# Patch embedding, rotary attention and top-4 expert mixture over 64 images

A Trainium2 kernel in raw Bass, and a series of changes to it. Each change is traced through the code, then its result is given.

The kernel embeds 64 images as 1024 tokens in eight tiles of 128, runs attention within each image, then a router and eight gated experts whose weighted outputs are summed in yacc and added to h. Each compute engine walks one list from stages() (the tensor engine a slightly reordered copy), takes expert steps 0 to 7 there, and runs the remaining steps in a Fori loop followed by an unrolled tail. Four PSUM banks form a ring: the tensor engine counts filled jobs on ready, and the reader of a bank counts releases on that bank's free semaphore. The scalar engine makes high parts and activations, gpsimd makes low parts and small elementwise work, and the vector engine does statistics, routing and accumulation. Semaphore counts order the engines against one another, and link orders dependent instructions within the vector and gpsimd queues.

## The inputs

The reference program's inputs, by name, type and shape:

~~~text
x: float32 [64, 3, 64, 64]
L0_tok_W: float32 [256, 768]
L0_tok_b: float32 [256]
L0_tok_pos_emb: float32 [16, 256]
L0_attn_w_in: float32 [768, 256]
L0_attn_w_out: float32 [256, 256]
L0_attn_ln_gamma: float32 [256]
L0_attn_ln_beta: float32 [256]
L0_ffn_router_weight: float32 [8, 256]
L0_ffn_router_bias: float32 [8]
L0_ffn_gate_up_proj: float32 [8, 1024, 256]
L0_ffn_gate_up_proj_bias: float32 [8, 1024]
L0_ffn_down_proj: float32 [8, 256, 512]
L0_ffn_down_proj_bias: float32 [8, 256]
~~~

## The kernel

This version passes the check below. Parts that the changes do not touch are left out, as marked.

~~~python
from contextlib import ExitStack
import numpy as np
import concourse.bass as bass
from concourse import mybir
P = 128
ALU = mybir.AluOpType
ACT = mybir.ActivationFunctionType
AX = mybir.AxisListType.X
F32 = mybir.dt.float32
F32R = mybir.dt.float32r
BF16 = mybir.dt.bfloat16
IMAGES, CH, IMG, PS = 64, 3, 64, 16
GRID = IMG // PS
SEQ = GRID * GRID
TOK = IMAGES * SEQ
NT = TOK // P
HALF = TOK // 2
TPH = NT // 2
D = 256
DK = D // P
FEAT = CH * PS * PS
FK = FEAT // P
HEADS, DH = 16, 16
SCALE = 1.0 / 4.0
EXPERTS, INNER, TOPK = 8, 512, 4
IC = INNER // P
ALPHA, LIMIT = 1.702, 7.0
EPS = 1e-5
QKV = 5 * D
GU = DK * 2 * INNER
WCOLS = GU + IC * D
WROW = WCOLS + 2 * IC
PIECE = 512
PIECES = WCOLS // PIECE
GU_PIECES = GU // PIECE
C_ID, C_MASK, C_EVEN, C_ODD, C_COS, C_SIN, C_TRI = 0, 128, 160, 161, 162, 178, 194
C_COLS = C_TRI + EXPERTS * EXPERTS
def stages():
    def turn(t):
        return [("norm1", t), ("x1T", t)]
    def chunk(half, c, what):
        return [(kind, (half, c)) for kind in what]
    def values(half):
        return [("v", t) for t in range(half * TPH, half * TPH + TPH)]
    qq, kk = ("q", "qs"), ("k", "ks")
    order = [("tok", 0), ("tok", 1), ("norm1", 0), ("tok", 2), ("wsplit", 0), ("norm1", 1), ("x1T", 0), ("tok", 3),
             ("norm1", 2), ("x1T", 1), ("wsplit", 1), ("tok", 4), ("norm1", 3), ("x1T", 2), ("tok", 5), ("x1T", 3)]
    for c in range(DK):
        order += chunk(0, c, qq + kk)
    while_weights = {0: values(0) + turn(4), 1: [("tok", 7)] + turn(6), 2: chunk(1, 0, qq), 3: chunk(1, 0, kk),
                     4: values(1), 5: [("logits", 0), ("split", 1)], 6: [("router", 0), ("split", 4)],
                     7: [("cTf", 0), ("cT", 0)]}
    before_mix = {0: [("tok", 6)] + turn(5), 1: turn(7), 2: chunk(1, 1, qq), 3: chunk(1, 1, kk), 4: [("split", 0)],
                  5: [("lgT", 0), ("split", 2), ("split", 3)], 6: [("split", 5)]}
    for t in range(NT):
        order += [("scores", t)]
        if t >= 2:
            order += [("spread3", t - 2)]
        if t >= 1:
            order += [("yT", t - 1)]
        if t >= 2:
            order += [("norm3", t - 2)]
        order += [("mask", t)]
        if t >= 2:
            order += [("x2T", t - 2)]
        order += while_weights.get(t, [])
        if t >= 1:
            order += [("proj", t - 1)]
        order += [("den", t)] + before_mix.get(t, [])
        if t >= 1:
            order += [("norm2", t - 1)]
        order += [("mix", t)]
    last = NT - 1
    order += [("spread3", last - 1), ("yT", last), ("norm3", last - 1), ("step", 0), ("proj", last),
              ("x2T", last - 1), ("step", 1), ("norm2", last), ("step", 2), ("spread3", last), ("norm3", last),
              ("step", 3), ("x2T", last), ("logits", 1), ("step", 4), ("lgT", 1), ("router", 1), ("cTf", 1), ("cT", 1),
              ("step", 5), ("share1", 0), ("step", 6), ("step", 7)]
    return order
def tensor_stages(order):
    late = [("cTf", 1), ("cT", 1)]
    order = [s for s in order if s not in late]
    at = order.index(("step", 5)) + 1
    return order[:at] + late + order[at:]
RELEASES = {"tok": 1, "x1T": 1, "q": 2, "qs": 1, "k": 2, "ks": 1, "v": 1, "yT": 1, "proj": 1, "x2T": 1, "logits": 1,
            "lgT": 1, "cT": 1, "cTf": 1, "mix": 4, "out": 1}
RING = 4
LAG = 3
def build(nc, A_x, A_wtok, A_tokb, A_pos, A_wqkv, A_wo, A_gamma, A_beta, A_rw, A_rb, A_wffn, A_bdown, A_const,
          A_sel, out):
    order = stages()
    pe_order = tensor_stages(order)
    sums = [s for s in order if s[0] in ("qs", "ks")]
# ... lines 93 to 98 left out
    def put(job, used):
        place[job] = used
        before[job] = {b: total[b] for b in used}
        for b in used:
            total[b] += RELEASES[job[0]] // len(used)
        through[job] = {b: total[b] for b in used}
# ... lines 105 to 115 left out
    with ExitStack() as ctx:
        def sb(name, shape, dt=F32):
            return ctx.enter_context(nc.sbuf_tensor(name, shape, dt))
        def sem(name):
            return ctx.enter_context(nc.semaphore(name))
        banks = [ctx.enter_context(nc.psum_tensor(f"bank{i}", [P, 512], F32)) for i in range(RING)]
        scores = ctx.enter_context(nc.psum_tensor("scores", [P, 4, 512], F32))
# ... lines 123 to 193 left out
        wtok_in, const_in, rows_in, wqkv_in, small_in = (sem(n) for n in ("wtok_in", "const_in", "rows_in",
                                                                         "wqkv_in", "small_in"))
        patch_in = [sem(f"patch_in{i}") for i in range(4)]
        raw_in = [sem(f"raw_in{i}") for i in range(2)]
        ready = sem("ring_ready")
        free = [sem(f"ring_free{i}") for i in range(RING)]
        chain, pchain, cz_ready = sem("dve_chain"), sem("pool_chain"), sem("cz_ready")
        wqh_ready, rwh_ready, rwl_ready = sem("wqh_ready"), sem("rwh_ready"), sem("rwl_ready")
        wql_ready = [sem(f"wql_ready{i}") for i in range(DK)]
        share_ready, zeroed = sem("share_ready"), sem("zeroed")
        identb_ready = sem("identb_ready")
        var_ready = [sem(f"var_ready{i}") for i in range(3)]
        rstd_ready = [sem(f"rstd_ready{i}") for i in range(3)]
        x1_ready, xhi_ready, x2_ready, x2hi_ready = sem("x1_ready"), sem("xhi_ready"), sem("x2_ready"), sem("x2hi_ready")
        roped = sem("roped")
        scored, exped, p_ready, den_ready = sem("scored"), sem("exped"), sem("p_ready"), sem("den_ready")
        plain_ready, zn_ready, h1_ready = sem("plain_ready"), sem("zn_ready"), sem("h1_ready")
        lsub_ready, ex_ready = sem("lsub_ready"), sem("ex_ready")
        comb_ready, parts_ready = sem("comb_ready"), sem("parts_ready")
        whi_ready, wlo_ready, bias_ready = sem("whi_ready"), sem("wlo_ready"), sem("bias_ready")
        gu_ready, gate_done, up_done, tanh_done = sem("gu_ready"), sem("gate_done"), sem("up_done"), sem("tanh_done")
        s_done, m_done, a_done = sem("s_done"), sem("m_done"), sem("a_done")
        ah_ready, al_ready, down_done, y_added = sem("ah_ready"), sem("al_ready"), sem("down_done"), sem("y_added")
        out_done = sem("out_done")
        def bank(job):
            return banks[place[job][0]]
        def arrived(eng, job):
            eng.wait_ge(ready, number[job] + 1)
        def freed(job):
            return free[place[job][0]]
        def taken(eng, job):
            for b in place[job]:
                eng.wait_ge(free[b], through[job][b])
        block = ctx.enter_context(nc.Block())
        @block.sync
        def _(sp):
# ... lines 230 to 238 left out
            for dst, src in ((rw, A_rw), (gamma, A_gamma.partition_broadcast(P)), (beta, A_beta.partition_broadcast(P)),
                             (rb, A_rb.partition_broadcast(P)), (wo, A_wo), (bdown, A_bdown), (sel, A_sel)):
                sp.dma_start(dst[:], src).then_inc(small_in, 16)
            for t in range(4, NT):
                arrived(sp, ("tok", t - 4))
# ... lines 244 to 246 left out
            for k in range(DK):
                sp.wait_ge(wql_ready[k], 1)
            sp.wait_ge(scored, TPH)
            sp.dma_start(raw[1][:], A_wffn[1]).then_inc(raw_in[1], 16)
            with sp.Fori(1, EXPERTS // 2) as it:
# ... lines 252 to 255 left out
            for t in range(NT):
                taken(sp, ("out", t))
                sp.dma_start(out[t * P:(t + 1) * P, :], h[:, t]).then_inc(out_done, 16)
            sp.wait_ge(out_done, 16 * NT)
        PER = 2 * 2 * IC
        LAST = EXPERTS // 2 - 1
        FIRST = sum(kind == "step" for kind, _ in order)
        def loop(eng, step, output):
            with eng.Fori(0, LAST) as it:
                for p in range(FIRST, FIRST + PER):
                    step(it, p)
            for p in range(FIRST, PER + IC):
                step(LAST, p)
                if p >= PER:
                    output(p - PER)
            for t in range(IC, NT):
                output(t)
        def no_output(t):
            pass
        def beyond(it, p):
            return isinstance(it, int) and (it == LAST and p >= PER or it == 0 and p < 0)
        def begins(it, p, slots):
            return isinstance(it, int) and it == 0 and p < slots
        def split_piece(it, p):
            k = p % (2 * IC) - 2
            if k < 0 or isinstance(it, int) and it == LAST and p >= 2 * IC:
                return None
            return it * 2 + p // (2 * IC) + 1, (p // (2 * IC) + 1) % 2, k
        @block.tensor
        def _(pe):
            def claim(job):
                for b in place[job]:
                    if before[job][b]:
                        pe.wait_ge(free[b], before[job][b])
            def split_product(dst, wh, wl, xhi, xlo, first, last):
                nc.tensor.matmul(dst, wh, xhi, start=first, stop=False)
                nc.tensor.matmul(dst, wh, xlo, start=False, stop=False)
                return nc.tensor.matmul(dst, wl, xhi, start=False, stop=last)
# ... lines 294 to 331 left out
            def share(it, unit):
                half = unit % 2
                if not begins(it, unit, 2):
                    pe.wait_ge(a_done, it * PER + (unit - 1) * IC)
                nc.tensor.matmul(share_ps[half][:], sel[:, bass.ds(it * 2 + unit // 2, 1)].rearrange("p e n -> p (e n)"),
                                 cT[:, half * HALF:(half + 1) * HALF], start=True, stop=True).then_inc(share_ready, 1)
            def step(it, p):
                if not beyond(it, p):
                    gate_up(it, p)
                if p % IC == 2 and p > IC and not beyond(it, p + IC):
                    share(it, p // IC + 1)
                if not beyond(it, p - LAG):
                    down(it, p - LAG)
            def output(t):
                job = ("out", t)
                claim(job)
                if t == 0:
                    pe.wait_ge(a_done, EXPERTS * 2 * IC - IC)
                    pe.wait_ge(y_added, EXPERTS * 2 * DK - DK)
                if t == TPH:
                    pe.wait_ge(a_done, EXPERTS * 2 * IC)
                    pe.wait_ge(y_added, EXPERTS * 2 * DK)
                for c in range(DK):
                    last = nc.tensor.transpose(bank(job)[:, c * P:(c + 1) * P], yacc[:, c, t * P:(t + 1) * P], ident)
                last.then_inc(ready, 1)
            for kind, at in pe_order:
# ... lines 358 to 404 left out
                elif kind == "scores":
                    half, i0 = at // TPH, at % TPH * P
                    if at % TPH == 0:
                        for c in range(DK):
                            taken(pe, ("q", (half, c)))
                            taken(pe, ("k", (half, c)))
                        pe.wait_ge(roped, 4 * (half + 1))
                    if at >= 1:
                        pe.wait_ge(exped, at)
                    for c in range(DK):
                        for j in range(4):
                            for i in range(4):
                                rows = slice(32 * i, 32 * i + 32)
                                cols = slice(i0 + 32 * j, i0 + 32 * j + 32)
                                dst = scores[32 * j:32 * j + 32, i, c * 64:c * 64 + 64]
                                nc.tensor.matmul(dst, kr[rows, c, cols], qz[half][rows, c, :, cols],
                                                 start=True, stop=True)
                                dst = scores[32 * j:32 * j + 32, i, 128 + c * 64:128 + c * 64 + 64]
                                last = nc.tensor.matmul(dst, qn[half][rows, c, cols], kz[half][rows, c, :, cols],
                                                        start=True, stop=True)
                    last.then_inc(scored, 1)
                elif kind == "mix":
                    pe.wait_ge(p_ready, at + 1)
                    taken(pe, ("v", at))
                    for i in range(4):
                        for cs in range(4):
                            head = (cs // 2) * 8 + i * 2 + cs % 2
                            for j in range(4):
                                rows = slice(32 * j, 32 * j + 32)
# ... lines 434 to 464 left out
                elif kind == "cT":
                    pe.wait_ge(parts_ready, at + 1)
                    if at == 0:
                        pe.wait_ge(identb_ready, 1)
                    for i in range(TPH):
                        last = nc.tensor.transpose(bank(job)[:].bitcast(BF16)[0:3 * EXPERTS, i * P:(i + 1) * P],
                                                   parts[:, at * TPH + i].rearrange("p a b -> p (a b)"), identb[:])
                    last.then_inc(ready, 1)
                elif kind == "cTf":
                    pe.wait_ge(comb_ready, at + 1)
                    for i in range(TPH):
                        last = nc.tensor.transpose(bank(job)[0:EXPERTS, i * P:(i + 1) * P],
                                                   comb[:, at * TPH + i], ident)
                    last.then_inc(ready, 1)
                elif kind == "share1":
                    taken(pe, ("cT", 1))
                    pe.wait_ge(free[3], experts_from[3])
                    share(0, 1)
                elif kind == "step":
                    if at == 0:
                        pe.wait_ge(exped, NT)
                        taken(pe, ("cT", 0))
                        pe.wait_ge(cz_ready, 1)
# ... lines 488 to 495 left out
        def _(act_eng):
            def split_high(slot, k):
                nc.scalar.copy(whi[slot][:, k * PIECE:(k + 1) * PIECE],
                               raw[slot][:, k * PIECE:(k + 1) * PIECE]).then_inc(whi_ready, 1)
            def step(it, p):
                n, s = it * PER + p, p % 2
                if not beyond(it, p):
                    act_eng.wait_ge(gate_done, n + 1)
                    if not begins(it, p, 2):
                        act_eng.wait_ge(s_done, n - 1)
                    nc.scalar.activation(tanh[:, s], gate[:, s], ACT.Tanh, scale=ALPHA / 2).then_inc(tanh_done, 1)
                if not beyond(it, p - 1):
                    act_eng.wait_ge(a_done, n)
                    if not begins(it, p - 1, 4):
                        act_eng.wait_ge(down_done, n - 4)
                    nc.scalar.copy(ah[:, (p - 1) % 4], act[:, 1 - s]).then_inc(ah_ready, 1)
                piece = split_piece(it, p)
                if piece:
                    expert, slot, k = piece
                    if k == 0:
                        act_eng.wait_ge(raw_in[slot], (it + (p // (2 * IC) + 1) // 2) * 16 + 16)
                        if not begins(it, p, 2 * IC):
                            act_eng.wait_ge(gu_ready, (expert - 1) * (2 * IC * 2))
                    if k == GU_PIECES and not begins(it, p, 2 * IC):
                        act_eng.wait_ge(down_done, (expert - 1) * (2 * IC))
                    split_high(slot, k)
            for kind, at in order:
                job = (kind, at)
                if kind == "wsplit":
                    if at == 0:
                        act_eng.wait_ge(wqkv_in, 16)
                    nc.scalar.copy(wqh[:, at], raw[1][:, at * QKV:(at + 1) * QKV]).then_inc(wqh_ready, 1)
                elif kind in ("x1T", "x2T"):
                    arrived(act_eng, job)
                    nc.scalar.copy(xh[:, :, at * P:(at + 1) * P],
                                   bank(job)[:, 0:D].rearrange("p (c n) -> p c n", c=DK))\
                        .then_inc(xhi_ready if kind == "x1T" else x2hi_ready, 1)
                elif kind == "q":
                    half, c = at
                    arrived(act_eng, job)
                    nc.scalar.copy(qn[half][:, c], bank(job)[:]).then_inc(freed(job), 1)
                elif kind == "k":
                    half, c = at
                    arrived(act_eng, job)
                    if c == 0 and half == 0:
                        act_eng.wait_ge(const_in, 16)
                    nc.scalar.activation(kz[half][:, c, 0], bank(job)[:], ACT.Copy, scale=even)
                    nc.scalar.activation(kz[half][:, c, 1], bank(job)[:], ACT.Copy, scale=odd)\
                        .then_inc(freed(job), 1)
                elif kind == "v":
                    arrived(act_eng, job)
                    if at == TPH:
                        arrived(act_eng, ("mix", TPH - 1))
                    nc.scalar.copy(v[:, at % TPH], bank(job)[:, 0:D]).then_inc(freed(job), 1)
                elif kind == "scores":
                    act_eng.wait_ge(scored, at + 1)
                    if at >= 2:
                        act_eng.wait_ge(p_ready, at - 1)
                        act_eng.wait_ge(den_ready, at - 1)
                    nc.scalar.activation(e_sb[:, at % 2], scores[:, :, 0:256].rearrange("p i (y n) -> p i y n", y=2),
                                         ACT.Exp, scale=SCALE).then_inc(exped, 1)
                elif kind == "yT":
# ... lines 558 to 560 left out
                    nc.scalar.copy(yt[:, at % 2], bank(job)[:, 0:D].rearrange("p (c n) -> p c n", c=DK))\
                        .then_inc(freed(job), 1)
                elif kind == "split":
                    if at == 0:
                        act_eng.wait_ge(const_in, 16)
                        nc.scalar.copy(identb[:], ident).then_inc(identb_ready, 1)
                        act_eng.wait_ge(small_in, 16 * 7)
                        nc.scalar.copy(rwh[:], rw[:]).then_inc(rwh_ready, 1)
                        act_eng.wait_ge(raw_in[0], 16)
                    split_high(0, at)
                elif kind == "logits":
                    arrived(act_eng, job)
                    nc.scalar.copy(lgT[at], bank(job)[0:EXPERTS, :]).then_inc(freed(job), 1)
                elif kind == "router":
                    act_eng.wait_ge(lsub_ready, at + 1)
                    tiles = slice(at * TPH, (at + 1) * TPH)
                    nc.scalar.activation(ex[:, tiles], ex[:, tiles], ACT.Exp).then_inc(ex_ready, 1)
                elif kind == "cTf":
                    arrived(act_eng, job)
                    nc.scalar.copy(cTf[at], bank(job)[0:EXPERTS, :]).then_inc(freed(job), 1)
                elif kind == "cT":
                    arrived(act_eng, job)
                    act_eng.wait_ge(cz_ready, 1)
                    nc.scalar.copy(cT[0:3 * EXPERTS, at * HALF:(at + 1) * HALF],
                                   bank(job)[:].bitcast(BF16)[0:3 * EXPERTS, 0:HALF]).then_inc(freed(job), 1)
                elif kind == "step":
                    step(0, at)
            loop(act_eng, step, no_output)
        @block.gpsimd
        def _(pool):
            links = [0]
            def link(ins):
                links[0] += 1
                ins.then_inc(pchain, 1)
                pool.wait_ge(pchain, links[0])
            def split_low(slot, k):
                cols = slice(k * PIECE, (k + 1) * PIECE)
                nc.gpsimd.tensor_tensor(wlo[slot][:, cols], raw[slot][:, cols], whi[slot][:, cols].bitcast(F32),
                                        ALU.subtract).then_inc(wlo_ready, 1)
            def split_bias(slot):
                nc.gpsimd.tensor_tensor(bias[slot][:], raw[slot][:, WCOLS:WROW], offset[:], ALU.add)\
                    .then_inc(bias_ready, 1)
            def root(i, t):
                pool.wait_ge(var_ready[i], t + 1)
                nc.gpsimd.tensor_tensor(rstd[:, i, t], ve[:, i, t], power[:], ALU.pow).then_inc(rstd_ready[i], 1)
            def step(it, p):
                n = it * PER + p
                piece = split_piece(it, p)
                if piece:
                    expert, slot, k = piece
                    pool.wait_ge(whi_ready, expert * PIECES + k + 1)
                    if k == 0:
                        if not begins(it, p, 2 * IC):
                            pool.wait_ge(up_done, (expert - 1) * (2 * IC))
                        split_bias(slot)
                    split_low(slot, k)
                if not beyond(it, p - 1):
                    pool.wait_ge(ah_ready, n)
                    nc.gpsimd.tensor_tensor(al[:, (p - 1) % 4], act[:, (p - 1) % 2], ah[:, (p - 1) % 4].bitcast(F32),
                                            ALU.subtract).then_inc(al_ready, 1)
            nc.gpsimd.memset(power[:], -0.5)
            nc.gpsimd.memset(offset[:, 0:IC], 0.0)
            link(nc.gpsimd.memset(offset[:, IC:2 * IC], 1.0))
            nc.gpsimd.memset(cT[:], 0.0).then_inc(cz_ready, 1)
            for kind, at in order:
                if kind == "tok":
                    root(0, at)
                elif kind == "wsplit" and at == 0:
                    pool.wait_ge(wqh_ready, at + 1)
                    nc.gpsimd.tensor_tensor(wql[:, at], raw[1][:, at * QKV:(at + 1) * QKV], wqh[:, at].bitcast(F32),
                                            ALU.subtract).then_inc(wql_ready[at], 1)
                elif kind in ("qs", "ks"):
# ... lines 633 to 636 left out
                    if half and kind == "ks" and c == 0:
                        pool.wait_ge(scored, TPH)
                    if kind == "qs":
                        link(nc.gpsimd.tensor_tensor(ropec[:, b], ropec[:, b], ropes[:, b], ALU.add))
# ... lines 641 to 643 left out
                    else:
                        nc.gpsimd.tensor_tensor(kr[:, c], ropec[:, b], ropes[:, b], ALU.add).then_inc(roped, 1)
                elif kind == "mask":
                    pool.wait_ge(exped, at + 1)
                    if at == 0:
                        pool.wait_ge(const_in, 16)
                    plain = e_sb[:, at % 2, :, 1].rearrange("p i (g n) -> p i g n", n=32)
                    same = const[:, C_MASK:C_MASK + 32].unsqueeze(1).unsqueeze(1).broadcast_to([P, 4, 4, 32])
                    nc.gpsimd.tensor_tensor(plain, plain, same, ALU.mult).then_inc(plain_ready, 1)
                elif kind == "proj":
                    root(1, at)
                elif kind == "norm2":
                    pool.wait_ge(zn_ready, at + 1)
                    link(nc.gpsimd.tensor_tensor(z[:, at % 2], z[:, at % 2], gamma[:], ALU.mult))
                    link(nc.gpsimd.tensor_tensor(z[:, at % 2], z[:, at % 2], beta[:], ALU.add))
                    nc.gpsimd.tensor_tensor(h[:, at], h[:, at], z[:, at % 2], ALU.add).then_inc(h1_ready, 1)
                elif kind == "spread3":
                    root(2, at)
                elif kind == "split":
                    if at == 0:
                        pool.wait_ge(rwh_ready, 1)
                        nc.gpsimd.tensor_tensor(rwl[:], rw[:], rwh[:].bitcast(F32), ALU.subtract)\
                            .then_inc(rwl_ready, 1)
                        pool.wait_ge(raw_in[0], 16)
                        split_bias(0)
                    pool.wait_ge(whi_ready, at + 1)
                    split_low(0, at)
                elif kind == "step":
                    if at == 0:
                        pool.wait_ge(scored, NT)
                        nc.gpsimd.memset(yacc[:], 0.0).then_inc(zeroed, 1)
                    step(0, at)
            loop(pool, step, no_output)
        @block.vector
        def _(dve):
            links = [0]
            def link(ins):
                links[0] += 1
                ins.then_inc(chain, 1)
                dve.wait_ge(chain, links[0])
            def spread(i, t, src):
                link(nc.vector.bn_stats(stat[:, i, t], src))
                link(nc.vector.bn_aggr(mv[:, i, t], stat[:, i, t]))
                nc.vector.tensor_scalar(ve[:, i, t], mv[:, i, t, 1:2], EPS, None, ALU.add).then_inc(var_ready[i], 1)
            def normal(i, t, dst, src):
                dve.wait_ge(rstd_ready[i], t + 1)
                return nc.vector.tensor_scalar(dst, src, mv[:, i, t, 0:1], rstd[:, i, t], ALU.subtract, ALU.mult)
            def table(col):
                return const[:, col:col + SEQ].unsqueeze(1).broadcast_to([P, HALF // SEQ, SEQ])
            def route(at):
                tiles = slice(at * TPH, (at + 1) * TPH)
                l, x, c, r, m = lg[:, tiles], ex[:, tiles], comb[:, tiles], rest[:, tiles], lmax[:, tiles]
                k = rank[:, tiles]
                taken(dve, ("lgT", at))
                link(nc.vector.tensor_reduce(m, l, AX, ALU.max))
                nc.vector.tensor_tensor(x, l, m.unsqueeze(2).broadcast_to([P, TPH, EXPERTS]),
                                        ALU.subtract).then_inc(lsub_ready, 1)
                grid = [P, TPH, EXPERTS, EXPERTS]
                other, own = l.unsqueeze(2).broadcast_to(grid), l.unsqueeze(3).broadcast_to(grid)
                by_pair = above[:].rearrange("p (t a b) -> p t a b", t=TPH, a=EXPERTS)
                nc.vector.tensor_tensor(by_pair, other, own, ALU.is_gt)
                link(nc.vector.tensor_tensor(equal[:].rearrange("p (t a b) -> p t a b", t=TPH, a=EXPERTS), other, own,
                                             ALU.is_equal))
                before = const[:, C_TRI:C_COLS].unsqueeze(1).broadcast_to([P, TPH, EXPERTS * EXPERTS])
                flat = equal[:].rearrange("p (t n) -> p t n", t=TPH)
                link(nc.vector.tensor_tensor(flat, flat, before, ALU.mult))
                link(nc.vector.tensor_tensor(above[:], above[:], equal[:], ALU.add))
                link(nc.vector.tensor_reduce(k, by_pair, AX, ALU.add))
                link(nc.vector.tensor_scalar(k, k, TOPK - 0.5, None, ALU.is_lt))
                dve.wait_ge(ex_ready, at + 1)
                link(nc.vector.tensor_tensor(c, x, k, ALU.mult))
                link(nc.vector.tensor_reduce(m, c, AX, ALU.add))
                link(nc.vector.reciprocal(m, m))
                nc.vector.tensor_tensor(c, c, m.unsqueeze(2).broadcast_to([P, TPH, EXPERTS]), ALU.mult)\
                    .then_inc(comb_ready, 1)
                dve.wait_ge(comb_ready, at + 1)
                link(nc.vector.tensor_copy(parts[:, tiles, 0], c))
                link(nc.vector.tensor_tensor(r, c, parts[:, tiles, 0], ALU.subtract))
                link(nc.vector.tensor_copy(parts[:, tiles, 1], r))
                link(nc.vector.tensor_tensor(r, r, parts[:, tiles, 1], ALU.subtract))
                nc.vector.tensor_copy(parts[:, tiles, 2], r).then_inc(parts_ready, 1)
            def add_up(it, unit):
                half = unit % 2
                n = it * (PER // IC) + unit
                dve.wait_ge(down_done, n * IC + IC)
                if begins(it, unit, 1):
                    dve.wait_ge(zeroed, 1)
                else:
                    dve.wait_ge(y_added, n * DK)
                for c in range(DK):
                    dst = yacc[:, c, half * HALF:(half + 1) * HALF]
                    nc.vector.tensor_tensor(dst, y_ps[c][:], dst, ALU.add).then_inc(y_added, 1)
            def step(it, p):
                n, s, f = it * PER + p, p % 2, (p - 1) % 2
                if p % IC == LAG and not beyond(it, p - IC):
                    add_up(it, p // IC - 1)
                now, then = not beyond(it, p), not beyond(it, p - 1)
                b, m = bias[(p // (2 * IC)) % 2], p % IC
                if now:
                    if p % (2 * IC) == 0:
                        dve.wait_ge(bias_ready, it * 2 + p // (2 * IC) + 1)
                    dve.wait_ge(gu_ready, n * 2 + 1)
                    nc.vector.tensor_scalar(gate[:, s], gate_ps[s], b[:, m:m + 1], LIMIT, ALU.add, ALU.min)\
                        .then_inc(gate_done, 1)
                if then:
                    dve.wait_ge(s_done, n)
                    nc.vector.scalar_tensor_tensor(out=up[:, f], in0=up[:, f], scalar=1.0 - LIMIT, in1=gate[:, f],
                                                   op0=ALU.max, op1=ALU.mult).then_inc(m_done, 1)
                if now:
                    dve.wait_ge(gu_ready, n * 2 + 2)
                    if not begins(it, p, 2):
                        dve.wait_ge(a_done, n - 1)
                    nc.vector.tensor_scalar(up[:, s], up_ps[s], b[:, IC + m:IC + m + 1], LIMIT + 1, ALU.add,
                                            ALU.min).then_inc(up_done, 1)
                if then:
                    dve.wait_ge(m_done, n)
                    if not begins(it, p - 1, 2):
                        dve.wait_ge(al_ready, n - 2)
                    unit = (p - 1) // IC
                    dve.wait_ge(share_ready, it * (PER // IC) + unit + 1)
                    nc.vector.tensor_tensor(act[:, f], up[:, f], share_ps[unit % 2][:], ALU.mult).then_inc(a_done, 1)
                if now:
                    dve.wait_ge(tanh_done, n + 1)
                    nc.vector.scalar_tensor_tensor(out=gate[:, s], in0=tanh[:, s], scalar=1.0, in1=gate[:, s],
                                                   op0=ALU.add, op1=ALU.mult).then_inc(s_done, 1)
            def output(t):
                job = ("out", t)
                arrived(dve, job)
                nc.vector.tensor_tensor(h[:, t], bank(job)[:, 0:D], h[:, t], ALU.add).then_inc(freed(job), 1)
            dve.wait_ge(rows_in, 16 * 2)
            link(nc.vector.tensor_tensor(pos[:], pos[:], tokb[:], ALU.add))
            for kind, at in order:
                job = (kind, at)
                if kind == "tok":
                    arrived(dve, job)
                    nc.vector.tensor_tensor(h[:, at], bank(job)[:, 0:D], pos[:], ALU.add).then_inc(freed(job), 1)
                    taken(dve, job)
                    spread(0, at, h[:, at])
# ... lines 782 to 787 left out
                elif kind in ("x1T", "x2T"):
                    dve.wait_ge(xhi_ready if kind == "x1T" else x2hi_ready, at + 1)
                    cols = slice(at * P, (at + 1) * P)
                    nc.vector.tensor_tensor(xl[:, :, cols], bank(job)[:, 0:D].rearrange("p (c n) -> p c n", c=DK),
# ... lines 792 to 806 left out
                elif kind == "mask":
# ... lines 808 to 812 left out
                    nc.vector.tensor_tensor(p_sb[:, b].rearrange("p i (g n) -> p i g n", n=32),
                                            e_sb[:, b, :, 0].rearrange("p i (g n) -> p i g n", n=32),
                                            same, ALU.mult).then_inc(p_ready, 1)
                elif kind == "den":
                    b = at % 2
# ... lines 818 to 823 left out
                elif kind == "mix":
# ... lines 825 to 828 left out
                    for j in range(4):
                        rows = slice(32 * j, 32 * j + 32)
                        nc.vector.tensor_tensor(yn[rows, b].rearrange("p (g n) -> p g n", n=DH),
                                                banks[j][rows, 0:D].rearrange("p (g n) -> p g n", n=DH),
                                                rden[rows, b].unsqueeze(2).broadcast_to([32, HEADS, DH]),
                                                ALU.mult).then_inc(free[j], 1)
                elif kind == "proj":
                    arrived(dve, job)
                    if at >= 2:
                        dve.wait_ge(h1_ready, at - 1)
                    nc.vector.tensor_tensor(z[:, at % 2], bank(job)[:, 0:D], x1[:, at], ALU.add)\
                        .then_inc(freed(job), 1)
                    taken(dve, job)
                    spread(1, at, z[:, at % 2])
# ... lines 843 to 851 left out
                elif kind == "lgT":
                    if at == 0:
                        dve.wait_ge(small_in, 16 * 7)
                    arrived(dve, job)
                    nc.vector.tensor_tensor(lg[:, at * TPH:(at + 1) * TPH],
                                            bank(job)[:, 0:TPH * EXPERTS].rearrange("p (t e) -> p t e", t=TPH),
                                            rb[:].unsqueeze(1).broadcast_to([P, TPH, EXPERTS]), ALU.add)\
                        .then_inc(freed(job), 1)
                elif kind == "router":
                    route(at)
                elif kind == "step":
                    if at == 0:
                        dve.wait_ge(roped, 4 * 2)
                    step(0, at)
            loop(dve, step, output)
def constants():
    c = np.zeros((P, C_COLS), np.float32)
    c[:, C_ID:C_ID + P] = np.eye(P)
    p = np.arange(P)
    c[:, C_MASK:C_MASK + 32] = (p[:, None] % 32) // SEQ == np.arange(32)[None, :] // SEQ
# ... lines 872 to 877 left out
    c[:, C_COS:C_COS + SEQ] = np.tile(np.cos(args).T, (P // DH, 1))
    c[:, C_SIN:C_SIN + SEQ] = np.tile((np.sin(args) * sign).T, (P // DH, 1))
# ... lines 880 to 882 left out
def kernel(x, L0_tok_W, L0_tok_b, L0_tok_pos_emb, L0_attn_w_in, L0_attn_w_out, L0_attn_ln_gamma, L0_attn_ln_beta,
# ... lines 884 to 887 left out
    from concourse.bass_utils import run_bass_kernel_spmd
    def rows(w, chunks):
        return w.reshape(chunks, P, -1).transpose(1, 0, 2)
    x = np.asarray(x).reshape(IMAGES, CH, GRID, PS, GRID, PS).transpose(1, 3, 5, 0, 2, 4).reshape(FK, P, NT, P)
# ... lines 892 to 908 left out
    arrays = {
        "x": x, "wtok": rows(np.asarray(L0_tok_W).T, FK), "tokb": np.asarray(L0_tok_b),
        "pos": np.tile(np.asarray(L0_tok_pos_emb), (P // SEQ, 1)), "wqkv": wqkv, "wo": rows(wo, DK), "gamma": np.asarray(L0_attn_ln_gamma),
# ... lines 912 to 917 left out
    args = [nc.dram_tensor(f"in_{n}", a.shape, mybir.dt.from_np(a.dtype), kind="ExternalInput").ap()
            for n, a in arrays.items()]
    out = nc.dram_tensor("out", [TOK, D], F32, kind="ExternalOutput").ap()
# ... lines 921 to 924 left out
~~~

## The check

Each version is built for the chip and then run in the instruction-level simulator with its race detector on. The run must end, and the outputs must be finite and agree with the reference within bounds. A version can fail by a data race (a PSUM bank conflict among them), a semaphore race, a deadlock, NaN or inf, wrong values, a read of memory that it has not written, or a refusal by the build. The simulator fills memory that was never written with NaN and refuses most reads of bytes that still belong to an earlier tile.

## Change 1, to the kernel above

~~~diff
--- before.py
+++ after.py
@@ -732,7 +732,10 @@
                     dve.wait_ge(y_added, n * DK)
                 for c in range(DK):
                     dst = yacc[:, c, half * HALF:(half + 1) * HALF]
-                    nc.vector.tensor_tensor(dst, y_ps[c][:], dst, ALU.add).then_inc(y_added, 1)
+                    if begins(it, unit, 2):
+                        nc.vector.tensor_copy(dst, y_ps[c][:]).then_inc(y_added, 1)
+                    else:
+                        nc.vector.tensor_tensor(dst, y_ps[c][:], dst, ALU.add).then_inc(y_added, 1)
             def step(it, p):
                 n, s, f = it * PER + p, p % 2, (p - 1) % 2
                 if p % IC == LAG and not beyond(it, p - IC):
~~~

In add_up the addition of y_ps into yacc becomes a plain tensor_copy wherever begins(it, unit, 2) is true, and the memset and all waits stay. Two things are to be checked: whether the first add_up on each half of yacc, on whichever branch, leaves exactly y_ps there, and whether every tensor_copy into yacc is ordered after the gpsimd memset of those bytes.

`step(0, at)` issues steps 0 to 7 with `it` the integer 0; steps 8 onward start inside `with eng.Fori(0, LAST) as it:`, where `it` is a loop index. `add_up` runs where `p % IC == LAG`, so unit 0 comes at p = 7 and unit 1 at p = 11. `begins` asks for `isinstance(it, int)`, so `begins(it, unit, 2)` is true for unit 0 alone. Unit 0 copies y_ps into half 0. Unit 1 takes the `tensor_tensor` branch and adds y_ps to half 1, which `nc.gpsimd.memset(yacc[:], 0.0)` filled with zeros. Both halves end up holding y_ps.

The copies all belong to unit 0. Before them `begins(it, unit, 1)` is true, so the vector engine passes `dve.wait_ge(zeroed, 1)`, and the memset raises `zeroed` when it completes. Unit 1 waits for y_added at 1 * DK = 2, which only follows unit 0's two copies. Either branch increments `y_added` once per c, two per unit, so every later count `n * DK` is still met.

Verdict: it passes the check.

Result: the version passed the check.

## Change 2, to the kernel above

~~~diff
--- before.py
+++ after.py
@@ -726,9 +726,7 @@
                 half = unit % 2
                 n = it * (PER // IC) + unit
                 dve.wait_ge(down_done, n * IC + IC)
-                if begins(it, unit, 1):
-                    dve.wait_ge(zeroed, 1)
-                else:
+                if not begins(it, unit, 2):
                     dve.wait_ge(y_added, n * DK)
                 for c in range(DK):
                     dst = yacc[:, c, half * HALF:(half + 1) * HALF]
~~~

The wait on zeroed in add_up is dropped, and the y_added wait is now skipped wherever begins(it, unit, 2) is true. Two things are to be checked: whether the gpsimd memset of yacc is ordered before the first addition into yacc through the remaining semaphores, and whether any add_up that skips y_added has no earlier addition to the same half to wait for.

On gpsimd the memset of yacc is issued at stage `("step", 0)`, ahead of every subtraction into al; the first of these is in step(0, 1), and each raises `al_ready`. The vector engine runs `dve.wait_ge(al_ready, n - 2)` from p = 3 on, so in step(0, 6) it has waited for 4. The first `add_up` opens step(0, 7). The Trainium skill's GPSIMD page says that a Q7 core starts the next instruction when its share of the last is finished, and that an instruction completes only when all eight cores are done with their writes landed. A completed al subtraction therefore implies a completed memset.

`begins(it, unit, 2)` needs an integer `it` equal to 0. Unit 0 at p = 7 is the one such call. It is the first addition to half 0, with n = 0, so there is nothing earlier to await. Unit 1 comes at p = 11 inside `eng.Fori(0, LAST)`, where `it` is a loop index, and waits for y_added at 2. Unit 2, the next on half 0, waits for 4.

Verdict: it passes the check.

Result: the version passed the check.

## Change 3, on top of change 1

~~~diff
--- before.py
+++ after.py
@@ -200,7 +200,7 @@
         chain, pchain, cz_ready = sem("dve_chain"), sem("pool_chain"), sem("cz_ready")
         wqh_ready, rwh_ready, rwl_ready = sem("wqh_ready"), sem("rwh_ready"), sem("rwl_ready")
         wql_ready = [sem(f"wql_ready{i}") for i in range(DK)]
-        share_ready, zeroed = sem("share_ready"), sem("zeroed")
+        share_ready = sem("share_ready")
         identb_ready = sem("identb_ready")
         var_ready = [sem(f"var_ready{i}") for i in range(3)]
         rstd_ready = [sem(f"rstd_ready{i}") for i in range(3)]
@@ -669,9 +669,6 @@
                     pool.wait_ge(whi_ready, at + 1)
                     split_low(0, at)
                 elif kind == "step":
-                    if at == 0:
-                        pool.wait_ge(scored, NT)
-                        nc.gpsimd.memset(yacc[:], 0.0).then_inc(zeroed, 1)
                     step(0, at)
             loop(pool, step, no_output)
         @block.vector
@@ -726,9 +723,7 @@
                 half = unit % 2
                 n = it * (PER // IC) + unit
                 dve.wait_ge(down_done, n * IC + IC)
-                if begins(it, unit, 1):
-                    dve.wait_ge(zeroed, 1)
-                else:
+                if not begins(it, unit, 2):
                     dve.wait_ge(y_added, n * DK)
                 for c in range(DK):
                     dst = yacc[:, c, half * HALF:(half + 1) * HALF]
~~~

The gpsimd memset of yacc, with its wait on scored, and the semaphore zeroed are removed, and add_up skips its y_added wait wherever begins(it, unit, 2) is true. Two things are to be checked: whether the first add_up on each half of yacc, wherever it is issued, writes that half without reading it, and whether the first write of yacc still follows the work that scored covered.

`add_up` is called at p = 7 with unit 0 and at p = 11 with unit 1. Step 7 belongs to the list, where `it` is the integer 0, so `begins(it, unit, 2)` is true and half 0 is written by `tensor_copy`. Step 11 is issued inside `with eng.Fori(0, LAST) as it:`. There `it` is a loop index, `isinstance(it, int)` is false, and unit 1 takes the other branch, `tensor_tensor(dst, y_ps[c][:], dst, ALU.add)`. That reads half 1. The zeros it relied on came from the memset that the diff removes.

The order against `scored` holds: the scalar engine waits for `scored` at 8 in its last scores stage, raises `tanh_done` afterwards, and the vector engine awaits `tanh_done` in step(0, 0), well before step 7.

Half 1 therefore starts from leftover bytes, those that the removed wait on `scored` shows to be in use by the attention work until then. The seven later units on that half add to them, `output` transposes the sum, and tokens 512 to 1023 come out wrong.

Verdict: it gives wrong values.

Result: the version gave wrong values.

~~~text
output 0 (64, 16, 256): relative error 3.777e-01 (under 2e-2 is asked for); farthest at (32, 2, 244): 5.631497859954834 for -2.0514917373657227
~~~

## Change 4, on top of change 2

~~~diff
--- before.py
+++ after.py
@@ -669,9 +669,6 @@
                     pool.wait_ge(whi_ready, at + 1)
                     split_low(0, at)
                 elif kind == "step":
-                    if at == 0:
-                        pool.wait_ge(scored, NT)
-                        nc.gpsimd.memset(yacc[:], 0.0).then_inc(zeroed, 1)
                     step(0, at)
             loop(pool, step, no_output)
         @block.vector
~~~

The gpsimd memset of yacc is removed, together with its wait on scored and its increment of zeroed. Two things are to be checked: whether yacc holds zeros when the tensor_tensor of add_up first reads each half, and whether the first write of yacc still follows the work that the wait on scored covered.

Each addition in `add_up` is `nc.vector.tensor_tensor(dst, y_ps[c][:], dst, ALU.add)`, which has yacc both as output and as input. Unit 0 at p = 7 is the first on half 0, and unit 1 at p = 11 the first on half 1. Both need zeros in `dst`, and those came from `nc.gpsimd.memset(yacc[:], 0.0)`, which the diff deletes. Both first sums are therefore y_ps plus whatever the bytes held. The deleted `pool.wait_ge(scored, NT)` marks those bytes as used by attention work until the eighth score stage, so its leftover data is what is read.

The order against that work survives: the scalar engine waits for `scored` at 8 in its last scores stage, raises `tanh_done` only later, and the vector engine waits for `tanh_done` in step(0, 0), seven steps before unit 0.

No race arises, but the leftover data stays in the sum through all eight units of each half. `output` transposes yacc and adds it into h, so both halves of the output come out wrong.

Verdict: it gives wrong values.

Result: the version gave wrong values.

~~~text
output 0 (64, 16, 256): relative error 5.377e-01 (under 2e-2 is asked for); farthest at (32, 2, 244): 5.631497859954834 for -2.0514917373657227
~~~
